# A change to a kernel

A Trainium2 kernel in raw Bass. Each change is traced through the code before it is run; then its result is given, and at the end why.

## The inputs

The reference program's inputs, by name, type and shape:

~~~text
x: float32 [3125, 256]
src: int32 [50000]
dst: int32 [50000]
edge_attr_2: float32 [50000, 2]
L0_gnn_W_forward: float32 [64, 256]
L0_gnn_W_reverse: float32 [64, 256]
L0_gnn_attn_forward: float32 [1, 4, 64]
L0_mix_Wq: float32 [4, 256, 256]
L0_mix_Wk: float32 [4, 256, 256]
L0_mix_Wv: float32 [4, 256, 256]
L0_mix_Wo: float32 [4, 256, 256]
L0_mix_bo: float32 [4, 256]
L0_mix_ln1_g: float32 [4, 256]
L0_mix_ln1_b: float32 [4, 256]
L0_mix_W1: float32 [4, 256, 1024]
L0_mix_b1: float32 [4, 1024]
L0_mix_W2: float32 [4, 1024, 256]
L0_mix_b2: float32 [4, 256]
L0_mix_ln2_g: float32 [4, 256]
L0_mix_ln2_b: float32 [4, 256]
L0_ffn_gate_w: float32 [256, 8]
L0_ffn_gate_b: float32 [8]
L0_ffn_W1: float32 [8, 256, 512]
L0_ffn_b1: float32 [8, 512]
L0_ffn_W2: float32 [8, 512, 256]
L0_ffn_b2: float32 [8, 256]
L1_gnn_weight: float32 [512, 256]
L1_gnn_bias: float32 [256]
L1_mix_w_qkv: float32 [256, 768]
L1_mix_b_qkv: float32 [768]
L1_mix_kln_g: float32 [32]
L1_mix_kln_b: float32 [32]
L1_mix_vln_g: float32 [32]
L1_mix_vln_b: float32 [32]
L1_mix_w1: float32 [256, 256]
L1_mix_b1: float32 [256]
L1_mix_w2: float32 [256, 256]
L1_mix_b2: float32 [256]
L1_ffn_Wr: float32 [256, 8]
L1_ffn_br: float32 [8]
L1_ffn_W1: float32 [8, 256, 256]
L1_ffn_b1: float32 [8, 256]
L1_ffn_g1: float32 [8, 256]
L1_ffn_be1: float32 [8, 256]
L1_ffn_m1: float32 [8, 256]
L1_ffn_v1: float32 [8, 256]
L1_ffn_W2: float32 [8, 256, 256]
L1_ffn_b2: float32 [8, 256]
L1_ffn_g2: float32 [8, 256]
L1_ffn_be2: float32 [8, 256]
L1_ffn_m2: float32 [8, 256]
L1_ffn_v2: float32 [8, 256]
L1_ffn_Wo: float32 [8, 256, 256]
L1_ffn_bo: float32 [8, 256]
~~~

## The kernel

This version passes the check below. Parts that the changes do not touch are left out, as marked.

~~~python
from contextlib import ExitStack, contextmanager
import concourse.bass as bass
from concourse import mybir
F32 = mybir.dt.float32
R32 = mybir.dt.float32r
I32 = mybir.dt.int32
ALU = mybir.AluOpType
ACT = mybir.ActivationFunctionType
AX = mybir.AxisListType
P = 128
D = 256
H = D // P
N = 3125
TP = 125
NT = N // TP
GT = 5
NG = NT // GT
TS = TP + 1
E = 50000
CH = 128
NCH = 400
RW = 100
RR = NCH // RW
CG = 10
NCG = NCH // CG
GC = CG // 2
PR = CG // 2
NPR = NCH // 2
W = 48
WS = 128
# ... lines 31 to 34 left out
TW = 2 * MF + 2 * MH
# ... lines 36 to 39 left out
    def __call__(self, instruction, by=1):
# ... lines 41 to 46 left out
    def link(self, engine, instruction):
        self(instruction)
        engine.wait_ge(self.sem, self.value)
    def join(self, engine):
        engine.wait_ge(self.sem, self.value)
# ... lines 52 to 67 left out
NE = 8
MT = 4
# ... lines 70 to 87 left out
NUN = 32
# ... lines 89 to 92 left out
Y_EXP = Y_MOE + NT
# ... lines 94 to 98 left out
NGP = 60
NGA = NGR - NGP
W_KV = NGA - 2 * NG
NB_LOW = 2
LOW = NB_LOW * GT * TP
# ... lines 104 to 110 left out
Y_TAB = Y_EXP + 2 * NUN
# ... lines 112 to 118 left out
def build(nc, ctx, a, out):
    def sem(name):
        return ctx.enter_context(nc.semaphore(name))
    def sb(name, shape, dt=F32, scope=ctx):
        return scope.enter_context(nc.sbuf_tensor(name, shape, dt))
# ... lines 124 to 126 left out
    table1 = dram("table1", (N, 2 * D))
# ... lines 128 to 130 left out
    ident = sb("ident", [P, P])
    blocks = sb("blocks", [P, P])
    ones = sb("ones", [P, P])
    iota_i = sb("iota_i", [P, WS], I32)
    iota = sb("iota", [P, WS])
# ... lines 136 to 140 left out
    posT = sb("posT", [P, NCH])
    slot_i = sb("slot_i", [1, RW], I32)
    side = sb("side", [TP, 2, RW])
    rest_i = sb("rest_i", [1, 1], I32)
# ... lines 145 to 162 left out
    bnraw = sb("bnraw", [2 * 5 * NE, D], F32, s0a)
    bnp = sb("bnp", [P, 2, 5, NE * H], F32, s0a)
    bnh = sb("bnh", [P, 2, NE * H], F32, s0a)
# ... lines 166 to 186 left out
    pa = ctx.enter_context(nc.psum_tensor("pa", [P, 3, 512], F32))
    pb = ctx.enter_context(nc.psum_tensor("pb", [P, 2, 512], F32))
    pt = ctx.enter_context(nc.psum_tensor("pt", [P, 2, 512], F32))
    pg = ctx.enter_context(nc.psum_tensor("pg", [P, 1, 512], F32))
# ... lines 191 to 193 left out
    gat = sb("gat", [P, 2, GC, TW], F32, sg)
# ... lines 195 to 202 left out
    x0 = sb("x0", [TP, NT, D], F32, s1)
    src_r = sb("src_r", [RW, RR, CH], I32, s1)
    dst_r = sb("dst_r", [RW, RR, CH], I32, s1)
    attr_r = sb("attr_r", [RW, RR, CH, 2], F32, s1)
    srcf = sb("srcf", [RW, RR, CH], F32, s1)
    dstf = sb("dstf", [RW, RR, CH], F32, s1)
    relf = sb("relf", [RW, RR, CH], F32, s1)
    restf = sb("restf", [RW, RR, CH], F32, s1)
    tmpf = sb("tmpf", [RW, RR, CH], F32, s1)
    basef = sb("basef", [RW, RR // 2], F32, s1)
    rowmax = sb("rowmax", [RW, 1], F32, s1)
    restm = sb("restm", [1, 1], F32, s1)
# ... lines 215 to 228 left out
    posf = sb("posf", [RW, RR, CH], F32, s1)
    wrapf = sb("wrapf", [RW, RR, CH], F32, s1)
    row_i = sb("row_i", [P, 1], I32, s1)
    rowf = sb("rowf", [P, 1], F32, s1)
    g_base, g_slot, g_node, g_first, g_end = [sb(k, [RW, 1], F32, s1) for k in ("g_base", "g_slot", "g_node", "g_first", "g_end")]
    g_thr = sb("g_thr", [RW, NT - 1], F32, s1)
    g_cmp = sb("g_cmp", [RW, NT - 1], F32, s1)
    g_diag = sb("g_diag", [RW, RW], F32, s1)
# ... lines 237 to 379 left out
    trow1 = sb("trow1", [TP, GT, 2, D], R32, s7k)
# ... lines 381 to 469 left out
    for n in ("stage x_ld edge_ld w_ld const pool_w dve_w dve_go act_go pe_go "
              "mvr sdr hn_ready t_ps t_hi t_lo y_ps y_used row_st "
# ... lines 472 to 476 left out
              "n_st n_rs n_ap n_T n_hi n_lo h_st h_rs h_ap h_T h_hi h_lo q_sm q_T q_hi q_lo m_ps m_add "
              "kp_ps k_ev qp_ps q_ev kmax km_T km_red km_d km_go bc_ps k_sub k_corr k_exp q_sub q_exp "
              "t_acc cs_up tn_go tn_T ta_go cx_ps cx_go mo_ps mo_hi mo_lo d_ps d_add "
              "xin_ld p6_ld lg_go ex_go cw_go e_ready "
              "t1_st z_ready p7_ld kv_go sq_go kv_ready pe7 dve7 g7 "
              "ra_ld ra_used ra_oh ra_mm ra_w rb_ld rb_in rb_oh rb_mm rb_w rb_sum "
              "cwt cwg_in row_go rw0 rw1 rw2 rw3 rw4 o1_ready "
              "p9_ld f_ld0 f_ld1 f_split bn_go act9").split():
        s[n] = sem(n)
    past = {}
    for new, old, value in (("e_ld0", "wq_ld", 128), ("e_ld1", "bo_ld", 128), ("e_ld2", "wvo_ld", 128), ("e_ld3", "sm_ld", 320),
                            ("row2_st0", "row_st", 32 * NG + 16), ("row2_st1", "x_ld", 32), ("x_ld1", "p7_ld", 0), ("x_ld2", "p9_ld", 0),
                            ("x_ld3", "f_ld0", 0), ("x_ld4", "f_ld1", 0), ("be6_ld", "w_ld", 48),
                            ("tab_go", "tn_go", NL), ("acc1_0", "ta_go", NL), ("xg_ld0", "gat0", 16 * GC * NCG), ("xg_ld1", "gat1", 16 * GC * NCG),
# ... lines 491 to 496 left out
    xg = a["x"].rearrange("(g t p) d -> g p t d", g=NG, p=TP)
    og = out.rearrange("(g t p) d -> g p t d", g=NG, p=TP)
    def x_loaded(g):
        return s[f"x_ld{g}"] if g else s["x_ld"]
    def by_rows(dst, src_):
        for rows in (slice(0, 112), slice(112, TP)):
            yield dst[rows], src_[rows]
# ... lines 504 to 558 left out
    def _(sp):
# ... lines 560 to 564 left out
        part = E - full * row
        wide_ = full // 16 * 16
        srcs = src_r[:, :, :].rearrange("p r e -> p (r e)")
        dsts = dst_r[:, :, :].rearrange("p r e -> p (r e)")
        attrs = attr_r[:, :, :, :].rearrange("p r e c -> p (r e c)")
        def edge_rows(to, flat, first, n, at=0, size=row, k=1):
            sp.dma_start(to[first:first + n, at * k:(at + size) * k],
                         flat[(first * row + at) * k:((first + n - 1) * row + at + size) * k].rearrange("(p e) -> p e", p=n)
                         ).then_inc(s["edge_ld"], 16)
        def pad_rows(to, flat, k=1):
# ... lines 575 to 595 stand in the diff
            sp.dma_start(bor[:, l % 2, :], a["L0_mix_bo"][l:l + 1]).then_inc(s["bo_ld"], 16)
            sp.dma_start(b2r[:, l % 2, :], a["L0_mix_b2"][l:l + 1].to_broadcast([2, D])).then_inc(s["bo_ld"], 16)
# ... lines 598 to 612 left out
        for g in range(NG):
            sp.wait_ge(s["y_used"], g * GT + GT + 3)
            for to, of in by_rows(t0[g], trow[:, g * GT:(g + 1) * GT, :]):
                sp.dma_start(to, of).then_inc(s["row_st"], 16)
        sp.wait_ge(s["row_st"], 32 * NG + 16)
# ... lines 618 to 651 left out
        for to, of in by_rows(xin[:, :, :], a["x"].rearrange("(t p) d -> p t d", p=TP)):
            sp.dma_start(to, of).then_inc(s["xin_ld"], 16)
# ... lines 654 to 668 left out
        for e in range(NE):
# ... lines 670 to 676 left out
            if e < NG:
                sp.wait_ge(s["hn_ready"], T_MOE + (e + 1) * GT + 1)
                for to, of in by_rows(table2.rearrange("(g t p) c -> g p t c", g=NG, p=TP)[e], gate_rows(e)[:, :, :]):
                    sp.dma_start(to, of).then_inc(s[f"row2_st{e % 2}"], 16)
        def p9(out_, in_):
            sp.dma_start(out_, in_).then_inc(s["p9_ld"], 16)
# ... lines 683 to 685 left out
        def p7(out_, in_, slow=False):
            sp.dma_start(out_, in_, allow_slow_non_contiguous=slow).then_inc(s["p7_ld"], 16)
        sp.wait_ge(s["tab_go"], past["tab_go"] + 1)
        experts = unit_experts(mybir.EngineType.SP)
        def up_weights(u):
            if u >= 3:
                sp.wait_ge(s["up_ps"], F_MOE + (u - 2) * MT)
# ... lines 693 to 696 left out
        for u in range(NUN):
# ... lines 698 to 702 left out
            if u == 0:
# ... lines 704 to 708 left out
                for n, part in enumerate("gb"):
                    of = a[f"L1_mix_kln_{part}"]
                    for b in range(P // AD):
                        p7(kcol[b * AD:(b + 1) * AD, n:n + 1], of.rearrange("(p o) -> p o", o=1), True)
# ... lines 713 to 715 left out
                p7(mraw[:, 0:H, :], a["L1_mix_w1"].rearrange("(h p) n -> p h n", p=P))
                p7(mraw[:, H:2 * H, :], a["L1_mix_w2"].rearrange("(h p) n -> p h n", p=P))
# ... lines 718 to 727 stand in the diff
        def expert_loads(w):
            if w:
                sp.wait_ge(s["f_split"], w)
# ... lines 731 to 733 left out
        def store_half(b):
            for g in HALVES[b]:
                sp.wait_ge(s["y_used"], 3 + y_unit(max(m for m in range(NM) if UNIT_LIST[m][1] == g)) + SUB[1][1])
                for to, of in by_rows(og[g], z[:, g * GT:(g + 1) * GT, :]):
                    sp.dma_start(to, of).then_inc(s["out_st"], 16)
        sp.wait_ge(s["dve7"], 3)
        expert_loads(0)
        sp.wait_ge(s["const"], 6)
# ... lines 742 to 752 left out
    def _(pool):
        me = Tally(s["pool_w"])
        nc.gpsimd.memset(dst_r[96:RW, :, :], -1).then_inc(s["const"], 1)
        pool.wait_ge(s["const"], 1)
# ... lines 757 to 763 left out
        me(nc.gpsimd.affine_select(out=ident[:, :], in_=ident[:, :], compare_op=ALU.not_equal, fill=1.0,
                                   base=0, pattern=[[-1, P]], channel_multiplier=1))
        bl = blocks[:, :].rearrange("p (b e) -> p b e", e=32)
        me(nc.gpsimd.affine_select(out=bl, in_=bl, compare_op=ALU.is_ge, fill=0.0,
                                   base=0, pattern=[[-32, 4], [0, 32]], channel_multiplier=1))
        me.join(pool)
        me(nc.gpsimd.affine_select(out=bl, in_=bl, compare_op=ALU.is_ge, fill=0.0,
                                   base=31, pattern=[[32, 4], [0, 32]], channel_multiplier=-1))
# ... lines 772 to 774 left out
        pool.nop().then_inc(s["const"], 1)
        for g in range(NG):
            tiles = slice(g * GT, (g + 1) * GT)
            pool.wait_ge(s["mvr"], g + 1)
            me.link(pool, nc.gpsimd.tensor_tensor(x_rs[:, tiles], x_ve[:, tiles], x_half[:, :], ALU.pow))
            nc.gpsimd.tensor_tensor(x_nr[:, tiles], x_nm[:, tiles], x_rs[:, tiles], ALU.mult).then_inc(s["sdr"], 1)
        stage_end(pool, 1)
# ... lines 782 to 787 stand in the diff
                                        ).then_inc(s[f"gat{i % 2}"], 16)
        def n_root(l, g, part):
# ... lines 790 to 792 left out
            me.link(pool, nc.gpsimd.tensor_tensor(n_rs[:, j], n_ve[:, j], mhalf[:, j], ALU.pow))
# ... lines 794 to 804 left out
        pool.nop().then_inc(s["const"], 1)
# ... lines 806 to 808 left out
        for part in range(2):
# ... lines 810 to 841 left out
        nc.gpsimd.memset(acc[:, 0:2, :], 0.0).then_inc(s["const"], 1)
        ones_column(0)
        ones_column(1)
        def weigh_hots(n):
# ... lines 846 to 848 left out
            for at in (slice(0, 4), slice(4, CG)):
                cols = slice(n * CG + at.start, n * CG + at.stop)
# ... lines 851 to 867 left out
        me(nc.gpsimd.affine_select(out=tri[:, :, :], in_=tri[:, :, :], compare_op=ALU.is_ge, fill=0.0,
                                   base=-1, pattern=[[1, NE], [-1, NE]], channel_multiplier=0))
        me(nc.gpsimd.affine_select(out=um[:, :], in_=um[:, :], compare_op=ALU.is_ge, fill=0.0,
                                   base=-1, pattern=[[1, TP]], channel_multiplier=-1))
        me.join(pool)
        pool.nop().then_inc(s["const"], 1)
# ... lines 874 to 878 left out
        for u in range(NUN):
            if u >= 2:
                pool.wait_ge(s["xg_T"], past["xg_T"] + u - 1)
            for i in range(2):
# ... lines 883 to 888 stand in the diff
            if t >= 4:
                pool.wait_ge(s["cg_used"], past["cg_used"] + t - 3)
            for k in range(2):
# ... lines 892 to 901 stand in the diff
                for c in range(UC):
                    pool.indirect_dma_start(out=x_rows[:, 0, c, :].bitcast(F32), out_offset=None, in_=table1,
# ... lines 904 to 915 left out
        def out_root(h):
            t = TILES[h]
            pool.wait_ge(s["sq_go"], 2 * NT + h + 1)
            nc.gpsimd.tensor_tensor(ssr[:, t:t + 1], ss[:, t:t + 1], w_half[:, :], ALU.pow).then_inc(s["row_go"], 1)
        def row_root(h):
            t = TILES[h]
            pool.wait_ge(s["mvr"], Q_FFN1 + h + 1)
            me.link(pool, nc.gpsimd.tensor_tensor(w_rs[:, t:t + 1], w_ve[:, t:t + 1], w_half[:, :], ALU.pow))
            nc.gpsimd.tensor_tensor(w_nr[:, t:t + 1], w_nm[:, t:t + 1], w_rs[:, t:t + 1], ALU.mult).then_inc(s["sdr"], 1)
        def head_roots(first, end):
            for n in range(first, end + 2):
                if n - 2 >= first:
# ... lines 928 to 934 stand in the diff
            me(nc.gpsimd.memset(b[:, :, :], 0.0))
        me(nc.gpsimd.memset(w_half[:, :], -0.5))
        me.join(pool)
        pool.nop().then_inc(s["const"], 1)
# ... lines 939 to 943 left out
    def _(pe):
# ... lines 945 to 954 left out
        def y_product(y, k, j, rhs, cols=D, free=1):
            pe.wait_ge(s["y_used"], y + free)
# ... lines 957 to 961 left out
        pe.nop().then_inc(s["act_used"], 4)
        pe.nop().then_inc(s["t_ps"], GT)
        pe.wait_ge(s["const"], 2)
        pe.wait_ge(s["w_ld"], 48)
        for w in range(2):
            for h in range(H):
                nc.tensor.transpose(pb[:, 0, (w * H + h) * MF:(w * H + h + 1) * MF],
                                    wfr[:, w, h * P:(h + 1) * P], ident[0:MF, 0:MF])
        nc.tensor.transpose(pb[0:MF, 1, 0:MH], att[:, :], ident[0:MH, 0:MH]).then_inc(s["pe_go"], 1)
        pe.wait_ge(s["dve_go"], 1)
        for w in range(2):
            for h in range(H):
# ... lines 974 to 991 stand in the diff
                pe.wait_ge(s["t_hi"], t + 1)
                pe.wait_ge(s["t_lo"], t + 1)
            for h in range(H):
                last = nc.tensor.transpose(pt[:, t % 2, h * P:h * P + TP], z[:, t, h * P:(h + 1) * P], ident[0:TP, 0:TP])
            last.then_inc(s["t_ps"], 1)
        turn_rows(0)
        for t in range(NT):
# ... lines 999 to 1001 left out
            pe.wait_ge(s["y_used"], t + 1)
# ... lines 1003 to 1008 stand in the diff
            for k in range(parts):
                last = hi_lo_products(pb[:, f % 2, 0:n], lambda l: lhs(l, k), lambda r: rhs(r, k), k == 0, k == parts - 1)
            return last.then_inc(s["up_ps"], 1)
        def down(F, f, tiles, rhs, first, last, banks=unit_banks[0]):
# ... lines 1013 to 1265 left out
        nc.tensor.transpose(pb[0:MH, 0, 0:P], hmax[:, :], ident[:, :]).then_inc(s["pe_go"], 1)
        pe.wait_ge(s["dve_go"], 6 + RR)
        nc.tensor.matmul(pb[:, 1, 0:MH], ones[0:MH, :], hd4[:, :], start=True, stop=True).then_inc(s["pe_go"], 1)
# ... lines 1269 to 1305 left out
        pe.wait_ge(s["const"], 5)
# ... lines 1307 to 1313 left out
        def tile_logits(n):
            g, j = divmod(n, GT)
            pe.wait_ge(s["t_hi"], T_MOE + n + 3)
            if g >= 2 and j == 0:
                pe.wait_ge(s["y_used"], Y_MOE + (g - 1) * GT + 3)
# ... lines 1319 to 1326 left out
        pe.wait_ge(s["dve_go"], 8 + RR)
        nc.tensor.matmul(pa[0:TP, 0, 0:NT * NE], um[:, :], sel[:, :, :].rearrange("p t e -> p (t e)"), start=True, stop=True)
        nc.tensor.matmul(pa[:, 1, 0:NT * NE], ones[0:TP, :], sel[:, :, :].rearrange("p t e -> p (t e)"), start=True, stop=True).then_inc(s["pe_go"], 1)
        for g in range(NG):
            pe.wait_ge(s["dve_go"], 9 + RR + g)
# ... lines 1332 to 1335 left out
            last.then_inc(s["pe_go"], 1)
# ... lines 1337 to 1354 left out
        def expert_down(u, f):
            F = F_MOE + u * MT + f
# ... lines 1357 to 1359 left out
            for i in range(2):
                mm = nc.tensor.matmul(y_banks[u % 2][i][:, 0:D], hid[:, f, i * P:(i + 1) * P],
                                      e2[:, expert_of(experts, u), f, :].rearrange("p o d -> p (o d)"), start=f == 0, stop=f == MT - 1)
# ... lines 1363 to 1368 stand in the diff
        experts = unit_experts(mybir.EngineType.PE)
        for b in range(4):
# ... lines 1371 to 1375 left out
        for n in range(NUN * MT):
            u, f = divmod(n, MT)
            if n + 1 < NUN * MT:
# ... lines 1379 to 1389 stand in the diff
            pe.wait_ge(s["t_hi"], n + 1)
            pe.wait_ge(s["t_lo"], n + 1)
            for h in range(H):
                last = nc.tensor.transpose(pt[:, t % 2, h * P:h * P + TP], hn[:, t % GT, h * P:(h + 1) * P], ident[0:TP, 0:TP])
            last.then_inc(s["t_ps"], 1)
        def table_product(t):
            pe.wait_ge(s["t_lo"], T_L1 + t + 3)
            pe.wait_ge(s["y_used"], Y_TAB + t + 1)
            for h in range(H):
                last = hi_lo_products(pa[0:TP, t % 3, 0:D], lambda l: xT[l][:, t // GT, h, t % GT * TS:t % GT * TS + TP],
# ... lines 1400 to 1427 left out
        def kv_product(t, k):
            pe.wait_ge(s["y_used"], Y_L1 + 2 * t + k + 1)
# ... lines 1430 to 1433 left out
        def kv_sums(t):
            pe.wait_ge(s["kv_ready"], t + 1)
# ... lines 1436 to 1439 left out
            nc.tensor.matmul(v_bank[:, 0:D].rearrange("p (h c) -> p h c", h=H), ones[0:TP, :], kv[:, 4 * j + 2:4 * j + 4, 0:P], **at
                             ).then_inc(s["g7"], 1)
        for _ in range(6):
            nc.tensor.matmul(pb[:, 1, 0:P], ones[:, :], ones[:, :], start=True, stop=True)
        pe.wait_ge(s["dve7"], 1)
# ... lines 1445 to 1448 left out
        last.then_inc(s["pe7"], 1)
# ... lines 1450 to 1607 left out
    def _(act):
# ... lines 1609 to 1763 left out
        for part in range(2):
# ... lines 1765 to 1802 left out
        nc.scalar.activation(ex[:, 0, 0:1], ones[:, 0:1], ACT.Exp).then_inc(s["act_go"], 1)
# ... lines 1804 to 1806 left out
        act.wait_ge(s["dve_go"], 7 + RR)
# ... lines 1808 to 1834 left out
        nc.scalar.activation(hid[:, 0, 0:1], ones[:, 0:1], ACT.Gelu).then_inc(s["act_go"], 1)
# ... lines 1836 to 1843 left out
        act.nop().then_inc(s["f_hi"], NUN * MT)
# ... lines 1845 to 1848 left out
        nc.scalar.activation(acc1[:, :, :].rearrange("p t d -> p (t d)"), ones[0:TP, 0:1].to_broadcast([TP, (NT + 1) * D]), ACT.Copy,
# ... lines 1850 to 1853 left out
        def row_upper(t):
            act.wait_ge(s["t_ps"], GT + T_L1 + t + 1)
            nc.scalar.activation(xT[0][:, t // GT, :, t % GT * TS:t % GT * TS + TP],
# ... lines 1857 to 1864 stand in the diff
            t = g * GT
            act.wait_ge(s["row_go"], g + 1)
# ... lines 1867 to 1879 left out
            row_upper(t + 4)
            if g + 1 < NG:
# ... lines 1882 to 1888 stand in the diff
                act.wait_ge(s["y_used"], Y_L1 + 2 * n + 5)
                nc.scalar.activation(kvq[:, j, :, :].rearrange("p k (h c) -> p (k h) c", h=H), kv[:, 4 * j:4 * j + 4, 0:P], ACT.Square
                                     ).then_inc(s["sq_go"], 1)
                nc.scalar.activation(z[:, n, :], z[:, n, :], ACT.Identity, bias=r7[:, 1, n:n + 1], scale=r7[:, 2, n:n + 1]).then_inc(s["z_ready"], 1)
            if n:
                act.wait_ge(s["kv_go"], n)
                nc.scalar.activation(kvm[:, (n - 1) % GT, :], kvm[:, (n - 1) % GT, :], ACT.Sqrt).then_inc(s["sq_go"], 1)
        def unit_hidden(F, f, to, n, func, bias, scale=1.0, free=None):
# ... lines 1897 to 1924 left out
        for part in range(2):
            split_upper(0, part)
        def head(first, end):
            for n in range(first, end + 5):
# ... lines 1929 to 1942 left out
                if first <= n - 1 < end:
                    h = n - 1
                    t = TILES[h]
                    act.wait_ge(s["y_used"], y_head(h) + 4)
                    if h:
                        act.wait_ge(s["sq_go"], 2 * NT + h)
                    nc.scalar.activation(g_sq[:, :], g1[:, h % G_RING, :], ACT.Square, accum_out=ss[:, t:t + 1]).then_inc(s["sq_go"], 1)
# ... lines 1950 to 1970 left out
        act.wait_ge(s["bn_go"], 3)
# ... lines 1972 to 1987 left out
    def _(dve):
        me = Tally(s["dve_w"])
# ... lines 1990 to 2000 left out
        def norm_apply(q, t0, src):
            dve.wait_ge(s["sdr"], q + 1)
            me.link(dve, nc.vector.reciprocal(rstd[:, :], sd[:, :]))
            for j in range(GT):
                dve.wait_ge(s["t_ps"], t0 + j + 1)
                nc.vector.tensor_scalar(hn[:, j, :], src(j), mv[:, j, 0:1], rstd[:, j:j + 1],
                                        ALU.subtract, ALU.mult).then_inc(s["hn_ready"], 1)
# ... lines 2008 to 2010 left out
        def lower(t, j):
            dve.wait_ge(s["t_hi"], t + 3)
            nc.vector.tensor_tensor(hT[1][:, :, j, 0:TP],
                                    pt[:, j % 2, 0:H * P].rearrange("p (h c) -> p h c", h=H)[:, :, 0:TP],
                                    hT[0][:, :, j, 0:TP], ALU.subtract).then_inc(s["t_lo"], 1)
        dve.nop().then_inc(s["hn_ready"], 1)
        for n in ("row_st", "t1_st"):
            dve.nop().then_inc(s[n], 16)
        dve.nop().then_inc(s["g7"], 1)
        dve.nop().then_inc(s["t_lo"], 2)
        dve.nop().then_inc(s["f_lo"], 2)
        dve.nop().then_inc(s["y_used"], 3)
        dve.wait_ge(s["pe_go"], 1)
        nc.vector.tensor_copy(attT[:, :], pb[0:MF, 1, 0:MH]).then_inc(s["dve_go"], 1)
# ... lines 2025 to 2027 left out
        dve.wait_ge(s["pe_go"], 2)
# ... lines 2029 to 2034 left out
        nc.vector.tensor_tensor(wcat[1][:, :, :], wcf[:, :, :], wcat[0][:, :, :], ALU.subtract).then_inc(s["dve_go"], 1)
        def x_stats(g):
            tiles = range(g * GT, (g + 1) * GT)
            dve.wait_ge(x_loaded(g), 32)
            for t in tiles:
                me(nc.vector.bn_stats(x_bn[:, t, :], x0[:, t, :]))
            me.join(dve)
            for t in tiles:
                me(nc.vector.bn_aggr(x_mv[:, t, :], x_bn[:, t, :]))
            me.join(dve)
            of = slice(g * GT, (g + 1) * GT)
# ... lines 2046 to 2107 stand in the diff
            dve.wait_ge(s["t_hi"], t + 3)
# ... lines 2109 to 2114 stand in the diff
            return part.rearrange("p o d -> p (o d)") if n == 1 else part
        def tile_of(x, t, lo, hi):
            part = x[:, t:t + 1, lo:hi] if isinstance(t, int) else x[:, bass.ds(t, 1), lo:hi]
            return part.rearrange("p o c -> p (o c)")
        def lower_f(F, f, n):
            dve.wait_ge(s["f_hi"], F + 3)
            nc.vector.tensor_tensor(act_[1][:, f % 4, 0:n], gf[:, f % 2, 0:n], act_[0][:, f % 4, 0:n],
                                    ALU.subtract).then_inc(s["f_lo"], 1)
        def add_y(y, k, out_ap, in_ap, F=None):
            if F is None:
                dve.wait_ge(s["y_ps"], y + 1)
            else:
                dve.wait_ge(s["act_used"], F + 5)
                dve.nop().then_inc(s["y_ps"], 1)
            nc.vector.tensor_tensor(out_ap, pa[0:TP, k, 0:D], in_ap, ALU.add).then_inc(s["y_used"], 1)
# ... lines 2130 to 2139 left out
        dve.wait_ge(s["const"], 3)
# ... lines 2141 to 2171 left out
        def n_lower(l, g, p):
# ... lines 2173 to 2175 left out
            nc.vector.tensor_tensor(nT[1][:, :, r:r + n, 0:TP], turned(t_bank, n), nT[0][:, :, r:r + n, 0:TP], ALU.subtract).then_inc(s["n_lo"], 1)
# ... lines 2177 to 2427 left out
        for part in range(2):
# ... lines 2429 to 2500 left out
        nc.vector.tensor_reduce(hmax[:, :], hpart[:, :, :].rearrange("p k h -> p h k"), AX.X, ALU.max).then_inc(s["dve_go"], 1)
        dve.wait_ge(s["pe_go"], 4 + RR)
        me.link(dve, nc.vector.tensor_reduce(hm4[:, :], pb[0:MH, 0, 0:P], AX.X, ALU.max))
        nc.vector.tensor_tensor(hd4[:, :], ident[0:MH, 0:MH], hm4[:, 0:1].to_broadcast([MH, MH]), ALU.mult).then_inc(s["dve_go"], 1)
        dve.wait_ge(s["pe_go"], 5 + RR)
        nc.vector.scalar_tensor_tensor(hmb[:, :], pb[:, 1, 0:MH], -1.0, ones[:, 0:MH], ALU.mult, ALU.mult).then_inc(s["dve_go"], 1)
# ... lines 2507 to 2668 left out
        nc.vector.tensor_tensor(sel[:, :, :], fs[0:TP, 0], fs[0:TP, 1], ALU.add).then_inc(s["dve_go"], 1)
# ... lines 2670 to 2706 left out
        for g in range(NG):
            if g == 2:
                experts_of_units()
            if g >= 2:
                dve.wait_ge(s["pe_go"], 5 + RR + g)
# ... lines 2712 to 2718 left out
            nc.vector.tensor_tensor(oha[:, g % 2], oha[:, g % 2],
                                    idf[:, tiles].unsqueeze(1).unsqueeze(3).to_broadcast(hot_a), ALU.mult).then_inc(s["dve_go"], 1)
# ... lines 2721 to 2726 left out
        dve.wait_ge(s["pe_go"], 11 + RR)
        dve.wait_ge(s["tab_go"], past["tab_go"] + 1)
        nc.vector.tensor_copy(tabi[:, :], pg[:, 0, 0:2 * NUN]).then_inc(s["tab_go"], 1)
        experts = unit_experts(mybir.EngineType.DVE)
        def x_keep(u):
            dve.wait_ge(s["xg_T"], past["xg_T"] + u + 1)
            if u >= 2:
                dve.wait_ge(s["up_ps"], F_MOE + (u - 1) * MT)
            nc.vector.tensor_copy(xtT[:, u % 2], pt[:, u % 2, :].rearrange("p (k n) -> p k n", k=H)).then_inc(s["xg_up"], 1)
        def keep_y(u):
            for i in range(2):
                if i == 0:
                    dve.wait_ge(s["y_ps"], Y_EXP + 2 * u + 1)
                else:
                    dve.wait_ge(s["act_used"], F_MOE + u * MT + MT + 4)
                    dve.nop().then_inc(s["y_ps"], 1)
# ... lines 2743 to 2752 left out
        def centre_weights(h):
# ... lines 2754 to 2756 left out
            me.link(dve, nc.vector.tensor_reduce(means, w4, AX.X, ALU.add))
# ... lines 2758 to 2760 left out
        def split_weights(h):
            w3 = qw[:, h, :].rearrange("p (a x) -> p a x", x=3 * AD)
            for k in range(2):
# ... lines 2764 to 2769 stand in the diff
            if u + 2 < NUN:
                x_keep(u + 2)
            if u == 8:
                dve.wait_ge(s["p7_ld"], 32 + 16 * 25)
# ... lines 2774 to 2776 left out
            if u in (11, 12):
                split_weights(u - 11)
# ... lines 2779 to 2788 stand in the diff
        for k in range(2):
            me(nc.vector.memset(xT[k][:, :, :, :].rearrange("p g h (t c) -> p (g h t) c", c=TS)[:, :, TP:TS].bitcast(F32), 0.0))
        def lower_rows(t):
            dve.wait_ge(s["t_hi"], T_L1 + t + 3)
            at = slice(t % GT * TS, t % GT * TS + TP)
            nc.vector.tensor_tensor(xT[1][:, t // GT, :, at], pt[:, t % 2, 0:H * P].rearrange("p (h c) -> p h c", h=H)[:, :, 0:TP],
                                    xT[0][:, t // GT, :, at], ALU.subtract).then_inc(s["t_lo"], 1)
        def table_lower(t):
            dve.wait_ge(s["tr_hi"], past["tr_hi"] + t + 1)
            nc.vector.tensor_tensor(trow1[:, t % GT, 1, :], pa[0:TP, t % 3, 0:D], trow1[:, t % GT, 0, :], ALU.subtract).then_inc(s["y_used"], 1)
# ... lines 2799 to 2832 left out
        def one_hots1(n):
            if n < NGR:
                at = edge_group(n) * UG
                nc.vector.tensor_tensor(oh1[:, n % UB], iota[:, 0:TP].unsqueeze(1).to_broadcast([P, UG, TP]),
                                        posT[:, at:at + UG].unsqueeze(2).to_broadcast([P, UG, TP]), ALU.is_equal).then_inc(s["o1_ready"], 1)
# ... lines 2838 to 2848 left out
        def add_group(n, sums, last=None):
# ... lines 2850 to 2909 left out
            nc.vector.tensor_scalar(kvm[:, j, :], kvm[:, j, :], 1.0 / AD, EPS, ALU.mult, ALU.add).then_inc(s["kv_go"], 1)
# ... lines 2911 to 2919 left out
        nc.vector.tensor_copy(qT[:, :, :], pt[:, :, 0:D]).then_inc(s["dve7"], 1)
# ... lines 2921 to 3017 left out
        for part in range(2):
# ... lines 3019 to 3116 left out
~~~

## The check

Each version is built for the chip and then run in the instruction-level simulator with its race detector on. The run must end, and the outputs must be finite and agree with the reference within bounds. A version can fail by a data race, a semaphore race, a deadlock, NaN or inf, wrong values, a read of memory that it has not written, or a refusal by the build. The simulator fills memory that was never written with NaN and refuses most reads of bytes that still belong to an earlier tile. The race detector takes semaphore waits and drains, with what follows from them, as order. Queue order serves between TensorE's matmuls and transposes, except in the row-tile case below; on another engine it does not order a compute instruction's write after an earlier compute instruction's read, whatever the distance. It also counts as data races, when nothing orders them, two engines on one PSUM bank and 32-partition quadrant, reads included; two matmuls from different row tiles of one tiling mode into one bank and quadrant; and two Pool instructions in which different Q7 cores both read or both write the same 16 partitions, the cores being counted from each operand's start partition. A wait on an engine's compute instruction covers its earlier compute instructions. Most reads of SBUF or PSUM bytes last written under another tensor's name are refused, padding included.

## Change 1, to the kernel above

~~~diff
--- before.py
+++ after.py
@@ -575,21 +575,26 @@
             sp.dma_start(to[full:full + 1, part * k:row * k], flat[0:(row - part) * k].rearrange("(p e) -> p e", p=1)).then_inc(s["edge_ld"], 16)
             sp.dma_start(to[full + 1:RW, :], flat[0:(RW - full - 1) * row * k].rearrange("(p e) -> p e", e=row * k)).then_inc(s["edge_ld"], 16)
         flat_attr = a["edge_attr_2"].rearrange("e c -> (e c)")
+        def x_rows_load(g):
+            for to, of in by_rows(x0[:, g * GT:(g + 1) * GT, :], xg[g]):
+                sp.dma_start(to, of).then_inc(x_loaded(g), 16)
+        x_rows_load(0)
         edge_rows(dsts, a["dst"], 0, wide_)
         edge_rows(srcs, a["src"], 0, wide_)
-        edge_rows(attrs, flat_attr, 0, wide_, k=2)
+        x_rows_load(1)
         sp.wait_ge(s["const"], 1)
         edge_rows(dsts, a["dst"], wide_, full - wide_)
         edge_rows(dsts, a["dst"], full, 1, 0, part)
         edge_rows(srcs, a["src"], wide_, full - wide_)
         edge_rows(srcs, a["src"], full, 1, 0, part)
         pad_rows(srcs, a["src"])
+        x_rows_load(2)
+        edge_rows(attrs, flat_attr, 0, wide_, k=2)
         edge_rows(attrs, flat_attr, wide_, full - wide_, k=2)
         edge_rows(attrs, flat_attr, full, 1, 0, part, k=2)
         pad_rows(attrs, flat_attr, 2)
-        for g in range(NG):
-            for to, of in by_rows(x0[:, g * GT:(g + 1) * GT, :], xg[g]):
-                sp.dma_start(to, of).then_inc(x_loaded(g), 16)
+        for g in range(3, NG):
+            x_rows_load(g)
         def layer_loads(l):
             sp.dma_start(wqkr[:, :, 0:D], a["L0_mix_Wq"][l].rearrange("(h p) n -> p h n", p=P)).then_inc(s["wq_ld"], 16)
             sp.dma_start(wqkr[:, :, D:2 * D], a["L0_mix_Wk"][l].rearrange("(h p) n -> p h n", p=P)).then_inc(s["wq_ld"], 16)
@@ -718,10 +723,9 @@
                 p7(mb1[:, :], a["L1_mix_b1"].rearrange("(h p) -> p h", p=P), True)
         p7(bs2[:, 0, :], a["L1_mix_b2"].rearrange("(o n) -> o n", o=1).to_broadcast([TP, D]))
         p7(bs2[:, 1, :], a["L1_gnn_bias"].rearrange("(o n) -> o n", o=1).to_broadcast([TP, D]))
-        for g in range(NG):
-            sp.wait_ge(s["y_used"], 3 + Y_TAB + (g + 1) * GT)
-            for to, of in by_rows(table1.rearrange("(g t p) c -> g p t c", g=NG, p=TP)[g],
-                                  trow1[:, :, :, :].rearrange("p t k d -> p t (k d)").bitcast(F32)):
+        for t in range(NT):
+            sp.wait_ge(s["y_used"], 3 + Y_TAB + t + 1)
+            for to, of in by_rows(table1[t * TP:(t + 1) * TP], trow1[:, t % GT, :, :].rearrange("p k d -> p (k d)").bitcast(F32)):
                 sp.dma_start(to, of).then_inc(s["t1_st"], 16)
         p9(gwf[:, :, :], a["L1_ffn_Wr"].rearrange("(h p) e -> p h e", p=P))
         p9(lgb[:, :], a["L1_ffn_br"].rearrange("(o e) -> o e", o=1).to_broadcast([TP, NE]))
@@ -782,6 +786,8 @@
         def fetch(i):
             if i >= 2:
                 pool.wait_ge(s["msg_ready"], i - 1)
+            if i >= 1:
+                pool.wait_ge(s[f"gat{(i - 1) % 2}"], 16 * GC * ((i - 1) // 2 + 1))
             for c in range(GC):
                 pool.indirect_dma_start(out=gat[:, i % 2, c, :], out_offset=None, in_=table0,
                                         in_offset=bass.IndirectOffsetOnAxis(ap=srcT[:, i * GC + c:i * GC + c + 1], axis=0)
@@ -883,6 +889,9 @@
                 pool.indirect_dma_start(out=xtok[:, u % 2 * 2 + i, :], out_offset=None, in_=table2,
                                         in_offset=bass.IndirectOffsetOnAxis(ap=tabi[:, 2 * u + i:2 * u + i + 1], axis=0)
                                         ).then_inc(s[f"xg_ld{u % 2}"], 16)
+            if u == 4:
+                pool.wait_ge(s["bn_go"], 1)
+                nc.gpsimd.tensor_tensor(bnp[:, :, 3, :], bnp[:, :, 3, :], bnh[:, :, :], ALU.pow).then_inc(s["bn_go"], 1)
         for i in range(2):
             pool.wait_ge(s[f"yo_st{i}"], past[f"yo_st{i}"] + 16 * NUN)
         for t in range(NT):
@@ -892,10 +901,8 @@
                 pool.indirect_dma_start(out=cg_rows(t, k), out_offset=None, in_=yslots,
                                         in_offset=bass.IndirectOffsetOnAxis(ap=si[:, k * NT + t:k * NT + t + 1], axis=0)
                                         ).then_inc(s[f"cg_ld{t % 4}"], 16)
-        pool.wait_ge(s["bn_go"], 1)
-        nc.gpsimd.tensor_tensor(bnp[:, :, 3, :], bnp[:, :, 3, :], bnh[:, :, :], ALU.pow).then_inc(s["bn_go"], 1)
         with pool.If(rest_flag(pool) == 1):
-            pool.wait_ge(s["t1_st"], 32 * NG + 16)
+            pool.wait_ge(s["t1_st"], 32 * NT + 16)
             with pool.Fori(0, NU) as n:
                 pool.wait_ge(s["rb_in"], n + 1)
                 settle(pool)
@@ -928,7 +935,7 @@
                     row_root(n - 2)
                 if n < end:
                     out_root(n)
-        pool.wait_ge(s["t1_st"], 32 * NG + 16)
+        pool.wait_ge(s["t1_st"], 32 * NT + 16)
         fetch_groups(range(NGA + UB))
         pool.wait_ge(s["act_used"], F_FFN1 + 4)
         for b in be5:
@@ -974,18 +981,18 @@
                 last = nc.tensor.matmul(pb[:, 1, 8 + (w * H + h) * MH:8 + (w * H + h + 1) * MH],
                                         wfr[:, w, h * P:(h + 1) * P], attT[:, :], start=True, stop=True)
         last.then_inc(s["pe_go"], 1)
-        pe.wait_ge(s["dve_go"], 3)
-        for r in range(RR):
+        def turn_edges(r):
             pe.wait_ge(s["dve_go"], 3 + r)
             for k, rows in enumerate((srcf[:, r], relf[:, r], restf[:, r], attr_r[:, r, :, 0])):
                 nc.tensor.transpose(pb[:, 0, k * RW:(k + 1) * RW], rows, ident[0:RW, 0:RW])
             nc.tensor.transpose(pb[:, 1, 0:RW], attr_r[:, r, :, 1], ident[0:RW, 0:RW])
             nc.tensor.transpose(pb[:, 1, 256:256 + RW], posf[:, r], ident[0:RW, 0:RW])
             nc.tensor.transpose(pb[0:1, 1, P:P + RW], basef[:, r // 2:r // 2 + 1], ident[0:RW, 0:RW]).then_inc(s["pe_go"], 1)
-        pe.wait_ge(s["dve_go"], 3 + RR)
-        nc.tensor.matmul(pg[0:TP, 0, 0:RW], ones[0:RW, 0:TP], g_diag[:, :], start=True, stop=True)
-        nc.tensor.transpose(pg[0:1, 0, P:P + RW], g_slot[:, :], ident[0:RW, 0:RW])
-        nc.tensor.transpose(pb[0:1, 1, 256:256 + RW], rowmax[:, :], ident[0:RW, 0:RW]).then_inc(s["pe_go"], 1)
+        def turn_bases():
+            pe.wait_ge(s["dve_go"], 3 + RR)
+            nc.tensor.matmul(pg[0:TP, 0, 0:RW], ones[0:RW, 0:TP], g_diag[:, :], start=True, stop=True)
+            nc.tensor.transpose(pg[0:1, 0, P:P + RW], g_slot[:, :], ident[0:RW, 0:RW])
+            nc.tensor.transpose(pb[0:1, 1, 256:256 + RW], rowmax[:, :], ident[0:RW, 0:RW]).then_inc(s["pe_go"], 1)
         def turn_rows(t):
             pe.wait_ge(s["hn_ready"], t + 2)
             if t >= 2:
@@ -1003,6 +1010,10 @@
             for h in range(H):
                 last = hi_lo_products(pa[0:TP, t % 3, 0:TW], lambda l: hT[l][:, h, t % GT, 0:TP], lambda r: wcat[r][:, h, :], h == 0, h == H - 1)
             last.then_inc(s["y_ps"], 1)
+            if t in (10, 12, 14, 16):
+                turn_edges((t - 10) // 2)
+            if t == 18:
+                turn_bases()
         stage_end(pe, 1)
         def up(F, f, n, lhs, rhs, parts=H):
             pe.wait_ge(s["gf_done"], F + 1)
@@ -1363,6 +1374,11 @@
                 if f == MT - 1 and i == 0:
                     mm.then_inc(s["y_ps"], 1)
             mm.then_inc(s["act_used"], 1)
+        def turn_norms():
+            pe.wait_ge(s["p9_ld"], 32 + 16 * 10)
+            for h in range(H):
+                last = nc.tensor.transpose(pa[:, 2, h * P:h * P + 2 * 5 * NE], bnraw[:, h * P:(h + 1) * P], ident[0:2 * 5 * NE, 0:2 * 5 * NE])
+            last.then_inc(s["pe_go"], 1)
         for _ in range(12):
             nc.tensor.matmul(pb[:, 0, 0:P], ones[:, :], ones[:, :], start=True, stop=True)
         pe.wait_ge(s["tab_go"], past["tab_go"] + 1)
@@ -1379,11 +1395,11 @@
                 expert_up(*divmod(n + 1, MT))
             if f == 2 and u + 2 < NUN:
                 x_turn(u + 2)
+            if n == 1:
+                turn_norms()
+            if n == MT:
+                pe.wait_ge(s["bn_go"], 1)
             expert_down(u, f)
-        pe.wait_ge(s["p9_ld"], 32 + 16 * 10)
-        for h in range(H):
-            last = nc.tensor.transpose(pb[:, 0, h * P:h * P + 2 * 5 * NE], bnraw[:, h * P:(h + 1) * P], ident[0:2 * 5 * NE, 0:2 * 5 * NE])
-        last.then_inc(s["pe_go"], 1)
         def turn_row(t):
             n = T_L1 + t
             pe.wait_ge(s["hn_ready"], n + 2)
@@ -1857,8 +1873,8 @@
                                  pt[:, t % 2, 0:H * P].rearrange("p (h c) -> p h c", h=H)[:, :, 0:TP], ACT.Copy).then_inc(s["t_hi"], 1)
         def table_upper(t):
             act.wait_ge(s["y_ps"], Y_TAB + t + 1)
-            if t % GT == 0 and t:
-                act.wait_ge(s["t1_st"], t // GT * 32 + 16)
+            if t >= GT:
+                act.wait_ge(s["t1_st"], 32 * (t - GT + 1) + 16)
             nc.scalar.activation(trow1[:, t % GT, 0, :], pa[0:TP, t % 3, 0:D], ACT.Copy).then_inc(s["tr_hi"], 1)
         root(Q_ROWS)
         for g in range(NG):
@@ -1882,7 +1898,7 @@
                 root(g + 1 + Q_ROWS)
             table_upper(t + 3)
             table_upper(t + 4)
-        act.wait_ge(s["t1_st"], 32 * NG + 16)
+        act.wait_ge(s["t1_st"], 32 * NT + 16)
         for n in range(NT + 1):
             if n < NT:
                 j = n % GT
@@ -2046,62 +2062,75 @@
             me(nc.vector.tensor_scalar(x_nm[:, of], x_mv[:, of, 0], -1.0, None, ALU.mult))
             me.join(dve)
             nc.vector.tensor_scalar(x_ve[:, of], x_mv[:, of, 1], EPS, None, ALU.add).then_inc(s["mvr"], 1)
-        dve.wait_ge(s["edge_ld"], 16 * 13)
-        dve.wait_ge(s["const"], 2)
-        me(nc.vector.tensor_copy(iota[:, :], iota_i[:, :]))
-        me(nc.vector.tensor_copy(rowf[:, :], row_i[:, :]))
-        me(nc.vector.tensor_copy(srcf[:, :, :], src_r[:, :, :]))
-        me.link(dve, nc.vector.tensor_copy(dstf[:, :, :], dst_r[:, :, :]))
-        me.link(dve, nc.vector.tensor_scalar(basef[:, :], dstf[:, 0:RR:2, 0], 0.0, float(N - 1), ALU.max, ALU.min))
-        me.link(dve, nc.vector.tensor_scalar(g_base[:, :], dstf[:, 0, 0:1], 0.0, float(N - 1), ALU.max, ALU.min))
-        me(nc.vector.tensor_scalar(g_thr[:, :], iota[0:RW, 1:NT], float(TP), None, ALU.mult))
-        me.link(dve, nc.vector.tensor_scalar(g_base[0:NGP, :], g_base[0:NGP, :], float(LOW - TP), None, ALU.min))
-        me.link(dve, nc.vector.tensor_tensor(g_cmp[:, :], g_base[:, :].to_broadcast([RW, NT - 1]), g_thr[:, :], ALU.is_ge))
-        me.link(dve, nc.vector.tensor_reduce(g_slot[:, :], g_cmp[:, :], AX.X, ALU.add))
-        me.link(dve, nc.vector.tensor_scalar(g_node[:, :], g_slot[:, :], float(TP), None, ALU.mult))
-        me.link(dve, nc.vector.tensor_tensor(g_first[:, :], g_base[:, :], g_node[:, :], ALU.subtract))
-        me(nc.vector.tensor_scalar(g_end[:, :], g_first[:, :], float(TP), None, ALU.add))
-        me(nc.vector.tensor_scalar(g_diag[:, :], ident[0:RW, 0:RW], g_first[:, 0:1], None, ALU.mult))
-        me(nc.vector.tensor_tensor(relf[:, :, :].rearrange("p (a b) e -> p a (b e)", b=2),
-                                   dstf[:, :, :].rearrange("p (a b) e -> p a (b e)", b=2),
-                                   basef[:, :].unsqueeze(2).to_broadcast([RW, RR // 2, 2 * CH]), ALU.subtract))
-        me.link(dve, nc.vector.tensor_scalar(posf[:, :, :], dstf[:, :, :], g_node[:, 0:1], None, ALU.subtract))
         def flat(x):
             return x[:, :, :].rearrange("p r e -> p (r e)")
-        me.link(dve, nc.vector.tensor_scalar(tmpf[:, :, :], relf[:, :, :], 0.0, None, ALU.is_lt))
-        me.link(dve, nc.vector.scalar_tensor_tensor(flat(restf), flat(relf), float(W), flat(tmpf), ALU.is_ge, ALU.max))
-        me.link(dve, nc.vector.scalar_tensor_tensor(flat(tmpf), flat(posf), g_first[:, 0:1], flat(restf), ALU.is_lt, ALU.max))
-        me(nc.vector.tensor_scalar(wrapf[:, :, :], posf[:, :, :], float(TP), -float(TP), ALU.is_ge, ALU.mult))
-        me.link(dve, nc.vector.scalar_tensor_tensor(flat(restf), flat(posf), g_end[:, 0:1], flat(tmpf), ALU.is_ge, ALU.max))
-        me(nc.vector.tensor_scalar(tmpf[:, :, :], restf[:, :, :], -1.0, 1.0, ALU.mult, ALU.add))
-        me.link(dve, nc.vector.tensor_tensor(posf[:, :, :], posf[:, :, :], wrapf[:, :, :], ALU.add))
-        me(nc.vector.scalar_tensor_tensor(flat(relf), flat(relf), 1.0, flat(tmpf), ALU.add, ALU.mult))
-        me.link(dve, nc.vector.scalar_tensor_tensor(flat(posf), flat(posf), 1.0, flat(tmpf), ALU.add, ALU.mult))
-        me.link(dve, nc.vector.scalar_tensor_tensor(flat(restf), flat(dstf), 1.0, flat(restf), ALU.add, ALU.mult))
-        me.link(dve, nc.vector.tensor_scalar(restf[:, :, :], restf[:, :, :], -1.0, None, ALU.add))
-        me.link(dve, nc.vector.tensor_scalar(tmpf[:, :, :], restf[:, :, :], float(N) - 0.5, None, ALU.is_lt))
-        me.link(dve, nc.vector.tensor_tensor(tmpf[:, :, :], tmpf[:, :, :], restf[:, :, :], ALU.mult))
-        me(nc.vector.tensor_reduce(rowmax[:, :], tmpf[:, :, :].rearrange("p r e -> p (r e)"), AX.X, ALU.max))
-        me.join(dve)
-        nc.vector.tensor_scalar(rowmax[:, :], rowmax[:, :], -1.0, 1.0, ALU.max, ALU.add).then_inc(s["dve_go"], 1)
-        for r in range(RR):
-            if r in (0, 2):
-                x_stats(r // 2)
+        def edge_floats():
+            dve.wait_ge(s["edge_ld"], 16 * 13)
+            me(nc.vector.tensor_copy(srcf[:, :, :], src_r[:, :, :]))
+            me.link(dve, nc.vector.tensor_copy(dstf[:, :, :], dst_r[:, :, :]))
+        def edge_bases():
+            me(nc.vector.tensor_scalar(basef[:, :], dstf[:, 0:RR:2, 0], 0.0, float(N - 1), ALU.max, ALU.min))
+            me.link(dve, nc.vector.tensor_scalar(g_base[:, :], dstf[:, 0, 0:1], 0.0, float(N - 1), ALU.max, ALU.min))
+            me(nc.vector.tensor_scalar(g_thr[:, :], iota[0:RW, 1:NT], float(TP), None, ALU.mult))
+            me.link(dve, nc.vector.tensor_scalar(g_base[0:NGP, :], g_base[0:NGP, :], float(LOW - TP), None, ALU.min))
+            me.link(dve, nc.vector.tensor_tensor(g_cmp[:, :], g_base[:, :].to_broadcast([RW, NT - 1]), g_thr[:, :], ALU.is_ge))
+            me.link(dve, nc.vector.tensor_reduce(g_slot[:, :], g_cmp[:, :], AX.X, ALU.add))
+            me.link(dve, nc.vector.tensor_scalar(g_node[:, :], g_slot[:, :], float(TP), None, ALU.mult))
+            me.link(dve, nc.vector.tensor_tensor(g_first[:, :], g_base[:, :], g_node[:, :], ALU.subtract))
+            me(nc.vector.tensor_scalar(g_end[:, :], g_first[:, :], float(TP), None, ALU.add))
+            me(nc.vector.tensor_scalar(g_diag[:, :], ident[0:RW, 0:RW], g_first[:, 0:1], None, ALU.mult))
+        def edge_places():
+            me(nc.vector.tensor_tensor(relf[:, :, :].rearrange("p (a b) e -> p a (b e)", b=2),
+                                       dstf[:, :, :].rearrange("p (a b) e -> p a (b e)", b=2),
+                                       basef[:, :].unsqueeze(2).to_broadcast([RW, RR // 2, 2 * CH]), ALU.subtract))
+            me.link(dve, nc.vector.tensor_scalar(posf[:, :, :], dstf[:, :, :], g_node[:, 0:1], None, ALU.subtract))
+        def edge_outside(part):
+            if part == 0:
+                me.link(dve, nc.vector.tensor_scalar(tmpf[:, :, :], relf[:, :, :], 0.0, None, ALU.is_lt))
+                me.link(dve, nc.vector.scalar_tensor_tensor(flat(restf), flat(relf), float(W), flat(tmpf), ALU.is_ge, ALU.max))
+            else:
+                me(nc.vector.tensor_scalar(wrapf[:, :, :], posf[:, :, :], float(TP), -float(TP), ALU.is_ge, ALU.mult))
+                me.link(dve, nc.vector.scalar_tensor_tensor(flat(tmpf), flat(posf), g_first[:, 0:1], flat(restf), ALU.is_lt, ALU.max))
+                me.link(dve, nc.vector.scalar_tensor_tensor(flat(restf), flat(posf), g_end[:, 0:1], flat(tmpf), ALU.is_ge, ALU.max))
+        def edge_inside(part):
+            if part == 0:
+                me(nc.vector.tensor_scalar(tmpf[:, :, :], restf[:, :, :], -1.0, 1.0, ALU.mult, ALU.add))
+                me.link(dve, nc.vector.tensor_tensor(posf[:, :, :], posf[:, :, :], wrapf[:, :, :], ALU.add))
+            else:
+                me(nc.vector.scalar_tensor_tensor(flat(relf), flat(relf), 1.0, flat(tmpf), ALU.add, ALU.mult))
+                me.link(dve, nc.vector.scalar_tensor_tensor(flat(posf), flat(posf), 1.0, flat(tmpf), ALU.add, ALU.mult))
+        def edge_rest(part):
+            if part == 0:
+                me.link(dve, nc.vector.scalar_tensor_tensor(flat(restf), flat(dstf), 1.0, flat(restf), ALU.add, ALU.mult))
+                me.link(dve, nc.vector.tensor_scalar(restf[:, :, :], restf[:, :, :], -1.0, None, ALU.add))
+            else:
+                me.link(dve, nc.vector.tensor_scalar(tmpf[:, :, :], restf[:, :, :], float(N) - 0.5, None, ALU.is_lt))
+                me.link(dve, nc.vector.tensor_tensor(tmpf[:, :, :], tmpf[:, :, :], restf[:, :, :], ALU.mult))
+        def edge_flag():
+            me.link(dve, nc.vector.tensor_reduce(rowmax[:, :], flat(tmpf), AX.X, ALU.max))
+            nc.vector.tensor_scalar(rowmax[:, :], rowmax[:, :], -1.0, 1.0, ALU.max, ALU.add).then_inc(s["dve_go"], 1)
+        def edge_columns(r):
             dve.wait_ge(s["pe_go"], 3 + r)
             cols = slice(r, NCH, RR)
             me(nc.vector.tensor_copy(srcT[:, cols], pb[:, 0, 0:RW]))
             me(nc.vector.tensor_scalar(relT[:, cols], pb[:, 0, RW:2 * RW], -1.0, None, ALU.add))
-            me(nc.vector.tensor_scalar(posT[:, cols], pb[:, 1, 256:256 + RW], -1.0, None, ALU.add))
             me(nc.vector.tensor_copy(restT[:, cols], pb[:, 0, 2 * RW:3 * RW]))
             me(nc.vector.tensor_copy(dirT[:, 0, cols], pb[:, 0, 3 * RW:4 * RW]))
             me(nc.vector.tensor_copy(dirT[:, 1, cols], pb[:, 1, 0:RW]))
+            me(nc.vector.tensor_scalar(posT[:, cols], pb[:, 1, 256:256 + RW], -1.0, None, ALU.add))
             nc.vector.tensor_copy(base_i[:, r // 2:NPR:RR // 2], pb[0:1, 1, P:P + RW]).then_inc(s["dve_go"], 1)
-        dve.wait_ge(s["pe_go"], 3 + RR)
-        me(nc.vector.tensor_scalar(side[:, 0, :], pg[0:TP, 0, 0:RW], rowf[0:TP, 0:1], None, ALU.is_gt))
-        me(nc.vector.tensor_copy(slot_i[:, :], pg[0:1, 0, P:P + RW]))
-        me.link(dve, nc.vector.tensor_reduce(restm[:, :], pb[0:1, 1, 256:256 + RW], AX.X, ALU.max))
-        me.link(dve, nc.vector.tensor_scalar(side[:, 1, :], side[:, 0, :], -1.0, 1.0, ALU.mult, ALU.add))
-        nc.vector.tensor_scalar(rest_i[:, :], restm[:, :], 0.5, None, ALU.is_gt).then_inc(s["dve_go"], 1)
+        def edge_sides():
+            dve.wait_ge(s["pe_go"], 3 + RR)
+            me(nc.vector.tensor_scalar(side[:, 0, :], pg[0:TP, 0, 0:RW], rowf[0:TP, 0:1], None, ALU.is_gt))
+            me(nc.vector.tensor_copy(slot_i[:, :], pg[0:1, 0, P:P + RW]))
+            me.link(dve, nc.vector.tensor_reduce(restm[:, :], pb[0:1, 1, 256:256 + RW], AX.X, ALU.max))
+            me.link(dve, nc.vector.tensor_scalar(side[:, 1, :], side[:, 0, :], -1.0, 1.0, ALU.mult, ALU.add))
+            nc.vector.tensor_scalar(rest_i[:, :], restm[:, :], 0.5, None, ALU.is_gt).then_inc(s["dve_go"], 1)
+        dve.wait_ge(s["const"], 2)
+        me(nc.vector.tensor_copy(iota[:, :], iota_i[:, :]))
+        me(nc.vector.tensor_copy(rowf[:, :], row_i[:, :]))
+        x_stats(0)
+        x_stats(1)
         for t in range(NT):
             if t % GT == 0 and t // GT + 2 < NG:
                 x_stats(t // GT + 2)
@@ -2109,6 +2138,24 @@
             nc.vector.tensor_tensor(hT[1][:, :, t % GT, 0:TP],
                                     pt[:, t % 2, 0:H * P].rearrange("p (h c) -> p h c", h=H)[:, :, 0:TP],
                                     hT[0][:, :, t % GT, 0:TP], ALU.subtract).then_inc(s["t_lo"], 1)
+            if t == 1:
+                edge_floats()
+            if t == 2:
+                edge_bases()
+            if t == 3:
+                edge_places()
+            if t in (4, 5):
+                edge_outside(t - 4)
+            if t in (6, 7):
+                edge_inside(t - 6)
+            if t in (8, 9):
+                edge_rest(t - 8)
+            if t == 10:
+                edge_flag()
+            if t in (12, 14, 16, 18):
+                edge_columns((t - 12) // 2)
+            if t == 20:
+                edge_sides()
         stage_end(dve, 1)
         def zt(t, n=1):
             part = z[:, t:t + n, :] if isinstance(t, int) else z[:, bass.ds(t, n), :]
@@ -2764,6 +2811,10 @@
                 split([w[:, h, k, :].rearrange("p (a c) -> p a c", c=AD) for w in kvw], w3[:, :, (k + 1) * AD:(k + 2) * AD])
         x_keep(0)
         x_keep(1)
+        dve.wait_ge(s["pe_go"], 12 + RR)
+        me.link(dve, nc.vector.tensor_copy(bnp[:, :, :, :].rearrange("p n k (e h) -> p (n k) e h", h=H),
+                                           pa[:, 2, 0:H * P].rearrange("p (h c) -> p h c", h=H)[:, :, 0:2 * 5 * NE].rearrange("p h (a e) -> p a e h", e=NE)))
+        nc.vector.tensor_scalar(bnp[:, :, 3, :], bnp[:, :, 3, :], 1e-3, None, ALU.add).then_inc(s["bn_go"], 1)
         for u in range(NUN):
             if u:
                 keep_y(u - 1)
@@ -2779,10 +2830,6 @@
             if u in (13, 14):
                 split([w[:, u - 13, :] for w in awx], aw[:, u - 13, :])
         keep_y(NUN - 1)
-        dve.wait_ge(s["pe_go"], 12 + RR)
-        me.link(dve, nc.vector.tensor_copy(bnp[:, :, :, :].rearrange("p n k (e h) -> p (n k) e h", h=H),
-                                           pb[:, 0, 0:H * P].rearrange("p (h c) -> p h c", h=H)[:, :, 0:2 * 5 * NE].rearrange("p h (a e) -> p a e h", e=NE)))
-        nc.vector.tensor_scalar(bnp[:, :, 3, :], bnp[:, :, 3, :], 1e-3, None, ALU.add).then_inc(s["bn_go"], 1)
         dve.nop().then_inc(s["f_lo"], NUN * MT)
         dve.nop().then_inc(s["y_used"], 2 * NUN)
         dve.nop().then_inc(s["t_lo"], NT)
~~~

### Trace

1. Hunks in order.
- SP start: x0 loads of groups 0, 1, 2 move among the edge loads; `x_ld*` and `edge_ld` touched.
- SP table1: 25 per-tile stores replace 5 group stores; `trow1[:, t % GT]`, `t1_st`.
- Pool `fetch`: an extra wait on `gat{(i-1)%2}`.
- Pool: `pow` on `bnp` moves to u == 4.
- Pool: the two `t1_st` waits become 32*NT+16.
- PE: `turn_edges`, `turn_bases` become functions called at t = 10, 12, 14, 16 and 18; `pb`, `pg`, `pe_go`.
- PE: `turn_norms` at n == 1 into `pa` bank 2, wait on `bn_go` at n == MT.
- ACT: `table_upper` waits per tile, final wait 32*NT+16.
- DVE: edge preparation cut up over t = 1..20; `bnp` copy moves ahead of the expert loop.

2. SP start. The edge DMAs keep their number, so `edge_ld` 16*13 still means all of them. `x_rows_load(g)` puts 32 on each group's own semaphore, and `x_stats` waits for 32. Each g from 0 to 4 is loaded once. Only `const` 1 blocks SP, and Pool gives that first. Nothing here can stall.

3. PE and DVE in stage 1: can they block each other? `dve_go` stands at 2 after `wcat[1]`, on the old numbering that `turn_edges(0)` needs 3.
- DVE gives 3 in `edge_flag`, after lower(10). PE needs it after product 10, having already turned row 10, so DVE is not held by it.
- `turn_edges(0)` makes `pe_go` 3. DVE waits for that at t = 12, then gives `dve_go` 4. PE wants 4 after product 12.
- The middle trip: PE t = 14 needs 5, from DVE t = 14, which needs `pe_go` 4 from PE t = 12.
- The last: `turn_bases` at t = 18 needs 7, from `edge_columns(3)` at DVE t = 18, which needs `pe_go` 6 from PE t = 16. `edge_sides` at t = 20 needs 7, given at t = 18.
The chain always goes backwards in t. Each write to `pb` follows the DVE's last read through `dve_go`; from `turn_edges(1)` on, the last instruction, `base_i`, covers the earlier ones.

4. DVE data flow in the pieces.
- `iota` and `rowf` are joined inside `x_stats(0)`. `srcf` and `dstf` end in a link.
- `edge_bases` leaves `g_end` and `g_diag` unjoined; the link on `posf` in `edge_places` covers both before `g_end` is read.
- `edge_outside(1)` writes `wrapf` from a linked `posf`, then links `tmpf` and `restf`.
- `edge_inside(0)` writes `tmpf` unlinked, but the next link on `posf` covers it, and `relf` in part 1 reads it afterwards.
- `edge_rest` overwrites `restf` and `tmpf` only after links that cover their readers.
- `edge_flag` links the reduction. The arithmetic is that of the old sequence.

5. `fetch`. At i = 1 it waits for `gat0` >= 80, given by the five DMAs of fetch(0). At i = 2 it waits for `gat1` >= 80, and at i = 79 for `gat0` >= 80*40 = 3200, which matches the recorded past value 16*GC*NCG. Only DMAs already issued are counted on that parity. It closes.

6. Norms. PE at n = 1 waits for `p9_ld` 32+160. The lines that load `bnraw` are left out (three lines follow `def p9`), so their place is not visible. `turn_norms` writes 80 columns at offsets 0 and 128 of `pa` bank 2; the DVE view reads exactly those. `pe_go` becomes 12+RR. DVE needs only `x_keep(0)` and `x_keep(1)` before, whose turns precede the PE loop, since in the loop only u+2 is turned. PE then waits for `bn_go` 1 before expert_down(1, 0). The definition of `y_banks` is left out; the wait at n == MT fits bank 2 belonging to unit 1. Pool at u == 4 waits for `bn_go` 1, which DVE gives before its loop, so no cycle appears.

7. table1 stores, the data. For tile t, `table1[t*TP:(t+1)*TP]` is [125, 512] and `trow1[:, t % GT]` is viewed as [125, 512]. Shapes agree. SP waits for `y_used` 3+Y_TAB+t+1, which `table_lower(t)` gives after both halves are written. Two DMAs each add 16 to `t1_st`, after the 16 from the DVE nop; the total is 16+800 = 32*NT+16, as the final waits say.

8. table1 stores, the slot reuse. Does `act.wait_ge(s["t1_st"], 32 * (t - GT + 1) + 16)` prove that tile t-5 has been stored?
- For t = 5 it waits for 48 = 16 + 32, meant as both DMAs of tile 0. ACT then overwrites `trow1[:, 0, 0, :]`.
- Between tiles SP waits only for `y_used`, never for `t1_st`. Tiles 0 to 4 need no `t1_st` wait in `table_upper`, so ten DMAs can be in flight on one semaphore, able to add 160.
- The value 48 can therefore come from one DMA of tile 0 and one of tile 1, or from partial counts of all ten. The other DMA of tile 0 may still be reading slot 0.
- Does the SP queue make completion go in order? The Trainium skill's DMA page says HWDGE completion is not FIFO per issuing engine, and that two DMAs in flight on one semaphore can satisfy a wait meant for the first. The split at row 112 also gives DMAs of 112 and 13 rows, with different engine counts.
- For t = 12 the wait is 272 while tiles 8 to 11 may have stores in flight; the same question arises with the same answer.

9. Did the old form have this overlap? Group g+1 could reach its `y_used` value only after `table_upper` of its first tile had waited for (g+1)*32+16, so all stores of group g had ended before group g+1's were issued. At each wait the count was the full sum of everything issued. The new form drops exactly that property. Nothing else closes it: `table_lower` waits for `tr_hi` only, and `turn_row` has no wait on stores in the printed lines.

10. The final waits for 816 count every store, so Pool's gathers of table1 and ACT's next phase are ordered. Only the intermediate ones, t = 5 to 24, are open.

11. Weighing. The edge rearrangement, `fetch` and the norms close on the printed lines, apart from the unseen `bnraw` load place and `y_banks`. The fault is in `t1_st`: waits at partial values that stores of later tiles can meet, on every schedule where SP runs one tile ahead. The overwriting of `trow1` under an unfinished store is the consequence, a data race on the same spot, but the wait itself is the thing the detector objects to. The forecast is a semaphore race on `t1_st`; a data race on `trow1` ranks second, a deadlock around `p9_ld` a distant third.

Verdict before the run: it fails with a semaphore race (chance of passing: 7 in 100).

### Result

The version failed with a semaphore race.

~~~text
SemaphoreRace: Activation (I-29501) waits for semaphore $215 t1_st >= 48, which can be met by SP (I-854) (incremented it to 32), SP (I-855) (incremented it to 48) and also by SP (I-866) (incremented it to 160), SP (I-867) (incremented it to 176): on hardware the wait may pass after either.
~~~

## Trying a fix

Step 8 found it: the activation engine's `t1_st` >= 48 counts I-854 and I-855, the increments to 32 and 48, while I-866 and I-867 (160, 176) are SP stores issued without waiting for them. Each tile's stores must follow the previous tile's completion.

~~~diff
--- before.py
+++ after.py
@@ -726,4 +726,5 @@
         for t in range(NT):
             sp.wait_ge(s["y_used"], 3 + Y_TAB + t + 1)
+            sp.wait_ge(s["t1_st"], 32 * t + 16)
             for to, of in by_rows(table1[t * TP:(t + 1) * TP], trow1[:, t % GT, :, :].rearrange("p k d -> p (k d)").bitcast(F32)):
                 sp.dma_start(to, of).then_inc(s["t1_st"], 16)
~~~

Before tile t, the initial 16 and t pairs of stores give exactly 32 * t + 16, so the new wait can be met only by all of them. Every later increment is then ordered after those that the activation engine counts. Completion of an issued store needs no other engine, so no cycle arises, and the total stays 32 * NT + 16. The main risk is a hidden fault in the moved norms, whose loads and `y_banks` are left out. Chance of passing: 84 in 100.

The patched version passed the check.

The pass confirms that the added wait closes the `t1_st` race; no run tested the norms, `fetch` or edge hunks alone, and nothing ran on a chip. The patch cures the fault but adds more order than needed: stores of neighbouring tiles, in different `trow1` slots, no longer overlap. "Each tile's stores must follow the previous tile's completion" is too strong: a semaphore per slot would also make the counts exact.

## Why change 1 failed

A count proves a transfer finished only if every increment outside it is ordered after the wait or after the counted increments. The Trainium skill's DMA page gives the reason: completion is not FIFO per issuing engine. Before the change, `table_upper` waited for the full total before a new group could be written and stored. By that page a chip could overwrite `trow1` under an unfinished store; not run.

The trace in hindsight. The trace's forecast was right. Step 8 decided it, and step 9 correctly found the lost full-total wait.

Step 3 is false in "The chain always goes backwards in t": PE at t = 14 needs `dve_go` 5 from DVE at the same t = 14, and t = 18 needs 7 from DVE at t = 18. The DVE's waits on `pe_go` go back two tiles, which still leaves no cycle.

Step 6 rested on left-out lines (`bnraw` loads, `y_banks`). The patched version keeps those parts and passed, which settles the `p9_ld` and bank doubts for the simulator. The `trow1` overwrite ranked second has the same cause and is gone there.

To carry over. When stores out of a ring of slots are split finer while sharing one DMA semaphore, check that every increment a wait does not count is ordered after that wait or after the increments that it counts; if not, use one semaphore per slot, or let each store wait for the full count of the earlier ones and give up their overlap.
